# A change to a kernel

A Trainium2 kernel in raw Bass. Each change is traced through the code before it is run; then its result is given, and at the end why.

## The inputs

From the reference program:

~~~python
kernel_name = 'mk_dlrm_tower_d1_rec_r8_75e179'
~~~

The reference program's inputs, by name, type and shape:

~~~text
dense_ctx: float32 [2048, 16]
ids: int32 [2048, 40]
tbl_0: float32 [12500, 32]
tbl_1: float32 [125000, 32]
tbl_2: float32 [1000, 32]
tbl_3: float32 [1000, 32]
tbl_4: float32 [1250, 32]
tbl_5: float32 [1250, 32]
tbl_6: float32 [125000, 32]
tbl_7: float32 [1250, 32]
tbl_8: float32 [1250, 32]
tbl_9: float32 [1250, 32]
tbl_10: float32 [1250, 32]
tbl_11: float32 [12500, 32]
tbl_12: float32 [1000, 32]
tbl_13: float32 [1250, 32]
tbl_14: float32 [125000, 32]
tbl_15: float32 [1250, 32]
tbl_16: float32 [1250, 32]
tbl_17: float32 [1000, 32]
tbl_18: float32 [1250, 32]
tbl_19: float32 [1000, 32]
tbl_20: float32 [12500, 32]
tbl_21: float32 [12500, 32]
tbl_22: float32 [125000, 32]
tbl_23: float32 [12500, 32]
tbl_24: float32 [1000, 32]
tbl_25: float32 [1250, 32]
tbl_26: float32 [1250, 32]
tbl_27: float32 [125000, 32]
tbl_28: float32 [125000, 32]
tbl_29: float32 [12500, 32]
tbl_30: float32 [125000, 32]
tbl_31: float32 [1250, 32]
tbl_32: float32 [1000, 32]
tbl_33: float32 [1000, 32]
tbl_34: float32 [1000, 32]
tbl_35: float32 [1000, 32]
tbl_36: float32 [1000, 32]
tbl_37: float32 [1000, 32]
tbl_38: float32 [1000, 32]
tbl_39: float32 [1000, 32]
W_top1: float32 [32, 512]
b_top1: float32 [512]
W_top2: float32 [512, 256]
b_top2: float32 [256]
W_top3: float32 [256, 1]
L0_rec_W: float32 [780, 32, 32]
L0_rec_dense_w: float32 [780, 16]
L0_rec_dense_b: float32 [16]
L0_rec_gamma: float32 [16]
L0_rec_beta: float32 [16]
~~~

## The kernel

This version passes the check below. Parts that the changes do not touch are left out, as marked.

~~~python
import concourse.bass as bass
import concourse.mybir as mybir
from concourse.alu_op_type import AluOpType as ALU
from contextlib import ExitStack
F32 = mybir.dt.float32
F32R = mybir.dt.float32r
I32 = mybir.dt.int32
BF16 = mybir.dt.bfloat16
FP16 = mybir.dt.float16
ACT = mybir.ActivationFunctionType
AX = mybir.AxisListType
FIELDS, EMB, DENSE, BATCH = 40, 32, 16, 2048
LN_EPS = 1e-3
SLOTS = 4
GROUPS = FIELDS // SLOTS
CB = 256
BT = CB // 128
CHUNKS = BATCH // CB
GATHERS = SLOTS * BT
HID1, HID2 = 512, 256
M1, M2 = HID1 // 128, HID2 // 128
TILE = SLOTS * EMB
DIAG_B = 9 * EMB
PICK_STEPS = 2
PICKS = PICK_STEPS * SLOTS
PICK_ROWS = 1000
PICK_P = 125
PICK_V = PICK_ROWS // PICK_P
PARTS = 3
TILES = BATCH // 128
WSTAGE = 850
STAGE = 4 * WSTAGE
# ... lines 33 to 36 left out
    for step in range(GROUPS):
# ... lines 38 to 42 left out
BATCHES = batches_of_chunk()
NB = len(BATCHES)
W_WIDTH = {"full": SLOTS * TILE, "diag": 2 * (TILE + DIAG_B)}
W_START = [sum(W_WIDTH[b[0]] for b in BATCHES[:n]) for n in range(NB + 1)]
W_COLS = W_START[-1]
PIECES = W_COLS // STAGE
assert PIECES * STAGE == W_COLS and NB == 50
DIAG_WINDOW = {1: 0, 2: 2, 3: 5}
DIAG_SOURCE = {1: 3, 2: 1, 3: 2}
def first_batch(step):
    return min([n for n, b in enumerate(BATCHES) if b[3] == step], default=None)
def last_batch(step):
# ... lines 55 to 91 stand in the diff
    return min(PIECES, -(-W_START[b + 1] // STAGE) + 1)
def tower(nc, ids, pick_ids, iota, scratch, dense_ctx, tables, w_pairs, dense_w, dense_b, gamma, beta, eye, group_sum,
          w1, b1, w2, b2, w3, out):
    order = position_order()
    ctx = ExitStack()
    with ctx:
        def sb(name, shape, dt=F32):
            return ctx.enter_context(nc.sbuf_tensor(name, shape, dt))
        def sem(name):
            return ctx.enter_context(nc.semaphore(name))
        w_stack = sb("w_stack", [128, W_COLS], F32R)
# ... lines 103 to 105 left out
        dw = sb("dw", [128, NB * SLOTS, DENSE])
        index = sb("index", [128, (GROUPS - PICK_STEPS) * GATHERS], I32)
        x_rows = sb("x_rows", [128, GROUPS, BT, TILE])
        x_halves = sb("x_halves", [128, 2, BT * SLOTS, 2, 2, EMB])
        x_stack = sb("x_stack", [128, 2, SLOTS, CB], F32R)
        x_cols = sb("x_cols", [128, 2 * GROUPS, CB])
        u = sb("u", [128, U_RING, SLOTS, CB])
        ident = sb("ident", [128, 128])
        gsum = sb("gsum", [128, DENSE])
        ones = sb("ones", [1, 128])
        db_row = sb("db_row", [1, DENSE])
        gamma_b = sb("gamma_b", [128, DENSE])
        beta_b = sb("beta_b", [128, DENSE])
        w1_sb = sb("w1_sb", [2 * DENSE, HID1])
        w2_sb = sb("w2_sb", [128, M1, HID2])
        w3_sb = sb("w3_sb", [128, M2])
# ... lines 122 to 127 stand in the diff
        ln_sq = sb("ln_sq", [128, BT, DENSE])
        ln_var = sb("ln_var", [128, BT])
        ln_ve = sb("ln_ve", [128, BT])
        ln_root = sb("ln_root", [128, BT])
        ln_rstd = sb("ln_rstd", [128, BT])
        ln_z = sb("ln_z", [128, BT, DENSE])
        ln_g = sb("ln_g", [128, BT, DENSE])
        z_rows = sb("z_rows", [128, BT, 2 * DENSE])
        z_cols = sb("z_cols", [2 * DENSE, CB])
        hid = w_raw[:, :, :].rearrange("p a n -> p (a n)")
# ... lines 138 to 145 stand in the diff
        parts = pool_cols[:, 0:n_parts // 2].bitcast(BF16).rearrange("p (t v s e) -> p t v s e", t=PICKS, v=PICK_V, s=PARTS)
        pick_table = pool_cols[:, n_parts // 2:n_parts // 2 + PICKS * PICK_V * EMB].rearrange(
            "p (t v e) -> p t v e", t=PICKS, v=PICK_V)
        one_hot = [u[0:PICK_P, i, :, :].rearrange("p a n -> p (a n)").bitcast(BF16) for i in range(U_RING)]
        halves_flat = x_halves[:, :, :, :, :, :].rearrange("p s g a h e -> p (s g a h e)")
        pick_ids_sb = halves_flat[0:PICKS, 0:BATCH].bitcast(I32)
        wide_ids = [halves_flat[:, i * BATCH // 2:(i + 1) * BATCH // 2].bitcast(FP16) for i in range(2)]
# ... lines 153 to 167 stand in the diff
        w_in = sem("w_in")
        dw_in, ident_in, mlp_in = sem("dw_in"), sem("ident_in"), sem("mlp_in")
        gather_turn = sem("gather_turn")
# ... lines 171 to 177 stand in the diff
        x_hi, x_lo, x_dup = sem("x_hi"), sem("x_lo"), sem("x_dup")
        cols_tp, stack_tp = sem("cols_tp"), sem("stack_tp")
        cols_ok, stack_ok = sem("cols_ok"), sem("stack_ok")
        t_ok, u_ok, summed = sem("t_ok"), sem("u_ok"), sem("summed")
        h_out = sem("h_out")
# ... lines 183 to 194 stand in the diff
        def _(pool):
            def gather(c, step):
                if step == PICK_STEPS:
                    pool.wait_ge(index_hi, 16 * (c + 1))
# ... lines 199 to 205 stand in the diff
                    for bt in range(BT):
                        n = (step - PICK_STEPS) * GATHERS + r * BT + bt
                        pool.indirect_dma_start(
                            x_rows[:, step, bt, r * EMB:(r + 1) * EMB], None, table,
                            bass.IndirectOffsetOnAxis(ap=index[:, n:n + 1], axis=0),
                        ).then_inc(gathered[step], 16)
# ... lines 212 to 217 left out
        def _(sp):
            half = (INDEX_SPLIT - PICK_STEPS) * GATHERS
            def load_indices(c, lo):
                if not isinstance(c, int) or c > 0:
                    for step in range(INDEX_SPLIT, GROUPS) if lo else range(PICK_STEPS, INDEX_SPLIT):
                        sp.wait_ge(gathered[step], rows_in(c - 1, step))
                src = ids[bass.ds(c, 1)].rearrange("a p n -> p (a n)")
                sp.dma_start(index[:, lo * half:(lo + 1) * half],
                             src[:, lo * half:(lo + 1) * half]).then_inc(index_lo if lo else index_hi, 16)
            def load_piece(n):
                sp.dma_start(w_raw[:, n % 2, :], w_pairs[n]).then_inc(staged[n % 2], 16)
            def copy_piece(n):
                sp.wait_ge(w_lo, n + 1)
                if n == PIECES - 1:
                    sp.wait_ge(wide_ok, 4 * PICKS)
                for quarter in range(4):
                    at = n * STAGE + quarter * WSTAGE
                    for part in range(4):
                        half_of = w_high if part < 2 else w_low
                        sp.dma_start(w_stack[part * EMB:(part + 1) * EMB, at:at + WSTAGE].bitcast(F32),
                                     half_of[quarter * EMB:(quarter + 1) * EMB, :].bitcast(F32)).then_inc(w_in, 16)
                if n + 2 < PIECES:
# ... lines 240 to 246 stand in the diff
            sp.dma_start(pick_ids_sb, pick_ids).then_inc(pick_ids_in, 16)
            sp.dma_start(ident[:, :], eye).then_inc(ident_in, 16)
            for t in range(PICKS):
                sp.dma_start(pick_table[:, t], tables[pick_field(t)].rearrange("(p v) e -> p v e", v=PICK_V))\
                  .then_inc(tables_in, 16)
                if t == 0:
                    sp.dma_start(iota_sb[:, :], iota).then_inc(iota_in, 16)
# ... lines 254 to 261 stand in the diff
                                 picked[:, t % 2, chunk * BT:(chunk + 1) * BT, :]).then_inc(stored[t % 2], 16)
                if t in PIECE_AFTER:
                    copy_piece(PIECE_AFTER[t])
            for i in range(2):
# ... lines 266 to 278 stand in the diff
                for step in range(PICK_STEPS):
                    load_picked(c, step)
        @block.scalar
        def _(act):
            def split_piece(n):
# ... lines 284 to 286 left out
                nc.scalar.activation(w_high[:, :], w_raw[:, n % 2, :], ACT.Copy).then_inc(w_hi, 1)
            def widen_ids(t):
                if t >= 2:
                    act.wait_ge(hot, PICK_V * (t - 1))
                for k in range(4):
                    act.wait_ge(wide_mm, 4 * t + k + 1)
                    nc.scalar.activation(wide_ids[t % 2][:, k * 512:(k + 1) * 512],
                                         wide_ps[:, (k % 2) * 512:(k % 2 + 1) * 512], ACT.Copy).then_inc(wide_ok, 1)
            def split_table(t):
                act.wait_ge(tables_in, 16 * PICKS)
# ... lines 297 to 331 stand in the diff
                   .then_inc(dense_in, 16)
            def norm_root(c):
# ... lines 334 to 355 stand in the diff
                for b in range(NB):
                    if before is None:
                        while pieces < pieces_before(b):
                            split_piece(pieces)
                            pieces += 1
                    elif b == HSUM_AT:
                        sums_out(before)
                        load_dense(before)
                    if before is not None and b == ROOT_AT:
# ... lines 365 to 391 stand in the diff
            nc.scalar.activation(select_r, ident[0:PICKS, 0:PICKS].unsqueeze(2).to_broadcast([PICKS, PICKS, 128]),
                                 ACT.Copy).then_inc(ids_ok, 1)
            act.wait_ge(ids_ok, 2)
# ... lines 395 to 408 stand in the diff
            with act.Fori(1, CHUNKS - 1) as c:
                chunk(c, c % 2, c - 1, c + 1)
            chunk(CHUNKS - 1, (CHUNKS - 1) % 2, CHUNKS - 2, None)
            sums_out(CHUNKS - 1)
            load_dense(CHUNKS - 1)
            norm_root(CHUNKS - 1)
            for n in range(MLP_STEPS):
                mlp_step(CHUNKS - 1, n)
            act.wait_ge(y_out, 16 * CHUNKS)
        @block.vector
        def _(dve):
            def split_piece(n):
                dve.wait_ge(w_hi, n + 1)
                nc.vector.tensor_tensor(w_low[:, :], w_raw[:, n % 2, :], w_high[:, :], ALU.subtract).then_inc(w_lo, 1)
            def split_table(t):
                dve.wait_ge(part_h, t + 1)
                nc.vector.tensor_tensor(part_rest[:, t % 2], pick_table[:, t], parts[:, t, :, 0, :],
                                        ALU.subtract).then_inc(part_hr, 1)
            def low_part(t):
                dve.wait_ge(part_m, t + 1)
                nc.vector.tensor_tensor(parts[:, t, :, 2, :], part_rest[:, t % 2], parts[:, t, :, 1, :],
                                        ALU.subtract).then_inc(part_l, 1)
            def one_hots(t, v):
                n = t * PICK_V + v
                if n >= U_RING:
                    dve.wait_ge(hot_used, n - U_RING + 1)
# ... lines 435 to 449 stand in the diff
            def multiply(c, b, parity):
                kind, q, k, step = BATCHES[b]
# ... lines 452 to 483 stand in the diff
                    op = nc.vector.tensor_reduce(ln_var[:, :], ln_sq[:, :, :], AX.X, ALU.add)
                elif n == 5:
                    op = nc.vector.tensor_scalar(ln_ve[:, :], ln_var[:, :], 1.0 / DENSE, LN_EPS, ALU.mult, ALU.add)
# ... lines 487 to 496 left out
            def chunk(c, parity, before, after):
                pieces = FIRST_PIECES
                for b in range(NB):
                    if before is None:
                        while pieces < pieces_before(b):
                            split_piece(pieces)
                            pieces += 1
# ... lines 504 to 515 stand in the diff
            low_part(0)
            for t in range(PICKS):
                dve.wait_ge(wide_ok, 4 * (t + 1))
                for v in range(PICK_V):
# ... lines 520 to 536 stand in the diff
            for n in range(LN_OPS):
# ... lines 538 to 677 stand in the diff
def pair_layout():
    out = []
    for b, (kind, q, k, _) in enumerate(BATCHES):
# ... lines 681 to 685 left out
        else:
            for g in range(2):
# ... lines 688 to 690 left out
                for s in (1, 2, 3):
                    at = w + TILE + (DIAG_WINDOW[s] + s) * EMB
# ... lines 693 to 695 left out
def kernel(**inputs):
# ... lines 697 to 705 left out
    dense_w = np.zeros((SLOTS, NB * SLOTS, DENSE), np.float32)
    for col, tile, slot, i, j in pair_layout():
# ... lines 708 to 711 left out
        dense_w[slot, tile] = dense_in[pair]
# ... lines 713 to 716 left out
    data = {
# ... lines 718 to 728 left out
        "group_sum": np.tile(np.eye(32, DENSE, dtype=np.float32), (SLOTS, 1)),
# ... lines 730 to 747 left out
~~~

## The check

Each version is built for the chip and then run in the instruction-level simulator with its race detector on. The run must end, and the outputs must be finite and agree with the reference within bounds. A version can fail by a data race, a semaphore race, a deadlock, NaN or inf, wrong values, a read of memory that it has not written, or a refusal by the build. The simulator fills memory that was never written with NaN and refuses most reads of bytes that still belong to an earlier tile.

## Change 1, to the kernel above

~~~diff
--- before.py
+++ after.py
@@ -55,37 +55,41 @@
     if step % 2 == 0:
         return first_batch(step + 1)
     return max(n for n, b in enumerate(BATCHES) if b[3] == step)
-U_RING = 3
-def u_previous(b):
-    slot = b % U_RING
+T_RING = 3
+U_RING = 4
+def slot_age(b, ring):
     n = b - 1
-    while (n % NB) % U_RING != slot:
+    while (n % NB) % ring != b % ring:
         n -= 1
     return b - n
-def places():
-    prep, tp = {}, {}
-    for step in range(2, GROUPS + 2):
-        own = [n for n, b in enumerate(BATCHES) if b[3] == min(step - 1, GROUPS - 1)]
-        a = own[0] + len(own) // 2 - 1
-        if step == GROUPS:
-            a = own[0] + 1
-        if step == GROUPS + 1:
-            a = own[-1] - 3
-        prep.setdefault(a, []).append(step)
-        tp.setdefault(own[-1] if step == GROUPS + 1 else min(a + 2, own[-1]), []).append(step)
-    return prep, tp
-PREP_AT, TP_AT = places()
+PREP = {2: (None, None, None, 0, 1), 3: (0, 0, 1, 2, 3), 4: (1, 2, 4, 5, 6), 5: (4, 5, 7, 8, 9),
+        6: (8, 10, 12, 13, 14), 7: (13, 15, 16, 18, 19), 8: (20, 22, 23, 25, 26), 9: (27, 29, 30, 32, 33),
+        10: (35, 37, 38, 41, 42), 11: (39, 40, 43, 49, 49), 12: (44, 45, 46, None, None)}
+HI, LO, COLS, STACK0, STACK1 = range(5)
+MLP_KINDS = [("rows", 0)] + [("turn", 0)] + [("layer1", m) for m in range(M1)] \
+    + [("layer2", m) for m in range(2 * M2)] + [("layer3", 0)]
+MLP_STEPS = len(MLP_KINDS)
+MLP_AT = dict(zip((10, 27, 29, 31, 34, 35, 36, 37, 39, 40, 43), range(MLP_STEPS)))
+HSUM_AT = 3
+LN_OPS = 10
+ROOT_OP = 5
+LN_AT = {12 + n + (2 if n > ROOT_OP else 0): n for n in range(LN_OPS)}
+ROOT_AT = 12 + ROOT_OP + 1
 INDEX_SPLIT = (PICK_STEPS + GROUPS) // 2
-HSUM_AT = 1
 PIECE_AFTER = {1: 0, 3: 1, 5: 2, 7: 3}
 FIRST_PIECES = len(PIECE_AFTER)
-MLP_STEPS = 2 + M1 + M2 + 1
-MLP_AT = {3: 0, 18: 1, **{20 + 2 * m: 2 + m for m in range(M1 + M2 + 1)}}
-LN_OPS = 10
-ROOT_OP = 5
-LN_AT = {5 + n + (2 if n > ROOT_OP else 0): n for n in range(LN_OPS)}
-ROOT_AT = 5 + ROOT_OP + 1
-assert max(MLP_AT) < NB - 2
+assert len(MLP_AT) == MLP_STEPS and max(LN_AT) < 27
+def steps_at(b, what):
+    return [step for step, at in sorted(PREP.items()) if at[what] == b]
+def side_uses(with_mlp, with_next):
+    out = []
+    for b in range(NB):
+        if with_mlp and b in MLP_AT:
+            out.append(("mlp", MLP_AT[b]))
+        out += [("stack", step, half) for half in (0, 1) for step in steps_at(b, STACK0 + half)
+                if step < GROUPS or with_next]
+        out += [("cols", step) for step in steps_at(b, COLS) if step < GROUPS or with_next]
+    return out
 def pick_field(t):
     return position_order()[SLOTS * (GROUPS - 1 - t // SLOTS) + t % SLOTS]
 def pieces_before(b):
@@ -122,6 +126,7 @@
         b1_sb = sb("b1_sb", [128, M1])
         b2_sb = sb("b2_sb", [128, M2])
         h_sums = sb("h_sums", [128, CB])
+        h_rows = sb("h_rows", [128, BT, DENSE])
         ln_sum = sb("ln_sum", [128, BT])
         ln_mean = sb("ln_mean", [128, BT])
         ln_cent = sb("ln_cent", [128, BT, DENSE])
@@ -138,8 +143,9 @@
         hid1 = hid[:, 0:M1 * CB].rearrange("p (m n) -> p m n", m=M1)
         hid2 = hid[:, M1 * CB:(M1 + M2) * CB].rearrange("p (m n) -> p m n", m=M2)
         y_row = sb("y_row", [1, CB])
-        picked = sb("picked", [128, 2, TILES, EMB])
-        part_rest = sb("part_rest", [PICK_P, 2, PICK_V, EMB])
+        picked = w2_sb[:, :, :].rearrange("p a n -> p (a n)").rearrange("p (i t e) -> p i t e", i=2, t=TILES)
+        part_rest = x_rows[0:PICK_P, 0:PICK_STEPS, :, :].rearrange("p i b n -> p i (b n)").rearrange(
+            "p i (v e) -> p i v e", v=PICK_V)
         iota_sb = sb("iota_sb", [128, PICK_V])
         pool_cols = x_cols[0:PICK_P, :, :].rearrange("p a n -> p (a n)")
         n_parts = PICKS * PICK_V * PARTS * EMB
@@ -153,15 +159,12 @@
         ids_r = w_stack[0:PICKS, W_COLS - BATCH:W_COLS]
         select_r = w_stack[0:PICKS, W_COLS - BATCH - PICKS * 128:W_COLS - BATCH].rearrange("k (t m) -> k t m", t=PICKS)
         assert BATCH + PICKS * 128 <= STAGE
-        t_ps = ctx.enter_context(nc.psum_tensor("t_ps", [128, 2, SLOTS, CB], F32))
-        stack_ps = ctx.enter_context(nc.psum_tensor("stack_ps", [128, SLOTS, CB], F32))
-        mlp_bank = ctx.enter_context(nc.psum_tensor("mlp_bank", [128, 512], F32))
+        t_ps = ctx.enter_context(nc.psum_tensor("t_ps", [128, T_RING, SLOTS, CB], F32))
+        side_ps = ctx.enter_context(nc.psum_tensor("side_ps", [128, 512], F32))
         h_ps = ctx.enter_context(nc.psum_tensor("h_ps", [128, 512], F32))
-        cols_ps = stack_ps[:, 0, :]
-        mlp_ps = mlp_bank[:, 0:CB]
-        picks_ps = t_ps[:, :, :, :].rearrange("p a r n -> p (a r n)").rearrange("p (k n) -> p k n", k=4)
+        picks_ps = t_ps[:, 0:2, :, :].rearrange("p a r n -> p (a r n)").rearrange("p (k n) -> p k n", k=4)
         picks_ps = picks_ps[:, :, 0:4 * PARTS * EMB].rearrange("p k (t s e) -> p k t s e", t=4, s=PARTS)
-        wide_ps = stack_ps[:, :, :].rearrange("p r n -> p (r n)")
+        wide_ps = t_ps[:, 2, :, :].rearrange("p r n -> p (r n)")
         index_hi, index_lo = sem("index_hi"), sem("index_lo")
         gathered = [sem(f"gathered{s}") for s in range(GROUPS)]
         staged = [sem(f"staged{i}") for i in range(2)]
@@ -171,7 +174,7 @@
         pick_ids_in, tables_in, iota_in = sem("pick_ids_in"), sem("tables_in"), sem("iota_in")
         ids_ok, wide_mm, wide_ok = sem("ids_ok"), sem("wide_mm"), sem("wide_ok")
         part_h, part_hr, part_m, part_l = sem("part_h"), sem("part_hr"), sem("part_m"), sem("part_l")
-        hot, hot_used, pick_sum = sem("hot"), sem("hot_used"), sem("pick_sum")
+        hot, hot_used, pick_high, pick_add, pick_sum = sem("hot"), sem("hot_used"), sem("pick_high"), sem("pick_add"), sem("pick_sum")
         stored = [sem(f"stored{i}") for i in range(2)]
         dense_in, y_out = sem("dense_in"), sem("y_out")
         w_hi, w_lo = sem("w_hi"), sem("w_lo")
@@ -183,12 +186,20 @@
         memset_ok = sem("memset_ok")
         mlp_mm, mlp_act, ln_op, root = sem("mlp_mm"), sem("mlp_act"), sem("ln_op"), sem("root")
         block = ctx.enter_context(nc.Block())
+        small = [(gsum[:, :], group_sum), (db_row[:, :], dense_b), (gamma_b[:, :], gamma.to_broadcast([128, DENSE])),
+                 (beta_b[:, :], beta.to_broadcast([128, DENSE])), (w1_sb[:, :], w1),
+                 (w2_sb[:, :, :], w2.rearrange("(k p) n -> p k n", p=128)),
+                 (w3_sb[:, :], w3), (b1_sb[:, :], b1), (b2_sb[:, :], b2)]
         def batch_no(c, b):
             return c * NB + b + 1
         def group_no(c, step):
             return c * GROUPS + step + 1
+        def stack_no(c, step, half):
+            return 2 * (c * GROUPS + step) + half + 1
         def mlp_no(c, n):
             return c * MLP_STEPS + n + 1
+        def first(c):
+            return isinstance(c, int) and c == 0
         def rows_in(c, step):
             return 16 * (c + 1) * (1 if step < PICK_STEPS else GATHERS)
         @block.gpsimd
@@ -199,7 +210,7 @@
                 if step == INDEX_SPLIT:
                     pool.wait_ge(index_lo, 16 * (c + 1))
                 if not isinstance(c, int):
-                    pool.wait_ge(stack_tp, group_no(c - 1, step))
+                    pool.wait_ge(stack_tp, stack_no(c - 1, step, 1))
                     pool.sem_inc(gather_turn, 1)
                 for r in range(SLOTS):
                     table = tables[order[SLOTS * (GROUPS - 1 - step) + r]]
@@ -240,7 +251,7 @@
                     load_piece(n + 2)
             def load_picked(c, step):
                 if not isinstance(c, int) or c > 0:
-                    sp.wait_ge(stack_tp, group_no(c - 1, step))
+                    sp.wait_ge(stack_tp, stack_no(c - 1, step, 1))
                 src = scratch[bass.ds(c, 1), step].rearrange("a p n -> p (a n)")
                 sp.dma_start(x_rows[:, step, :, :].rearrange("p b n -> p (b n)"), src).then_inc(gathered[step], 16)
             load_indices(0, 0)
@@ -254,8 +265,11 @@
             load_indices(0, 1)
             load_piece(0)
             load_piece(1)
+            for s in range(SLOTS):
+                sp.dma_start(dw[s * EMB:(s + 1) * EMB, :, :],
+                             dense_w[s:s + 1].to_broadcast([EMB, NB * SLOTS, DENSE])).then_inc(dw_in, 16)
             for t in range(PICKS):
-                sp.wait_ge(pick_sum, t + 1)
+                sp.wait_ge(pick_sum, 2 * (t + 1))
                 for chunk in range(CHUNKS):
                     dst = scratch[chunk, t // SLOTS].rearrange("p (b n) -> p b n", b=BT)
                     sp.dma_start(dst[:, :, (t % SLOTS) * EMB:(t % SLOTS + 1) * EMB],
@@ -266,13 +280,15 @@
                 sp.wait_ge(stored[i], 16 * CHUNKS * PICKS // 2)
             for step in range(PICK_STEPS):
                 load_picked(0, step)
-            for n in range(FIRST_PIECES, PIECES):
+            load_indices(1, 0)
+            copy_piece(FIRST_PIECES)
+            for step in range(PICK_STEPS):
+                load_picked(1, step)
+            load_indices(1, 1)
+            for n in range(FIRST_PIECES + 1, PIECES):
                 copy_piece(n)
-            for c in range(1, 2):
-                load_indices(c, 0)
-                load_indices(c, 1)
-                for step in range(PICK_STEPS):
-                    load_picked(c, step)
+            for dst, src in small:
+                sp.dma_start(dst, src).then_inc(mlp_in, 16)
             with sp.Fori(2, CHUNKS) as c:
                 load_indices(c, 0)
                 load_indices(c, 1)
@@ -297,35 +313,43 @@
                 nc.scalar.activation(parts[:, t, :, 0, :], pick_table[:, t], ACT.Copy).then_inc(part_h, 1)
                 act.wait_ge(part_hr, t + 1)
                 nc.scalar.activation(parts[:, t, :, 1, :], part_rest[:, t % 2], ACT.Copy).then_inc(part_m, 1)
-            def halves(c, step, parity):
+            def high_picked(t):
+                act.wait_ge(hot_used, PICK_V * (t + 1))
+                if t >= 2:
+                    act.wait_ge(stored[t % 2], 16 * CHUNKS * (t // 2))
+                own = picked[:, t % 2].rearrange("p (k t) e -> p k t e", k=4)
+                for i in range(2):
+                    ks = slice(2 * i, 2 * i + 2)
+                    nc.scalar.activation(own[:, ks], picks_ps[:, ks, :, 0, :], ACT.Copy).then_inc(pick_high, 1)
+            def high_half(c, step):
                 own = x_halves[:, step % 2]
-                q_rows = x_rows[:, step, :, :].rearrange("p b (s e) -> p (b s) e", e=EMB)
-                act.wait_ge(gathered[step], rows_in(c, step))
-                if not isinstance(c, int) or c * GROUPS + step >= 2:
-                    act.wait_ge(stack_tp, group_no(c, step) - 2)
+                rows = x_rows[:, step % GROUPS, :, :].rearrange("p b (s e) -> p (b s) e", e=EMB)
+                act.wait_ge(gathered[step % GROUPS], rows_in(c + step // GROUPS, step % GROUPS))
+                if not first(c) or step >= 2:
+                    act.wait_ge(stack_tp, stack_no(c, step - 2, 1))
                 nc.scalar.activation(own[:, :, :, 0, :].bitcast(F32R),
-                                     q_rows.unsqueeze(2).to_broadcast([128, BT * SLOTS, 2, EMB]),
+                                     rows.unsqueeze(2).to_broadcast([128, BT * SLOTS, 2, EMB]),
                                      ACT.Copy).then_inc(x_hi, 1)
-                act.wait_ge(cols_tp, group_no(c, step))
-                nc.scalar.activation(
-                    x_cols[:, bass.ds(parity * GROUPS + GROUPS - 1 - step, 1), :].rearrange("p a n -> p (a n)"),
-                    cols_ps, ACT.Copy).then_inc(cols_ok, 1)
+            def low_again(c, step):
+                own = x_halves[:, step % 2]
                 act.wait_ge(x_lo, group_no(c, step))
                 nc.scalar.activation(own[:, :, 1, 1, :].bitcast(F32R), own[:, :, 0, 1, :].bitcast(F32R),
                                      ACT.Copy).then_inc(x_dup, 1)
-            def stack(c, step):
-                act.wait_ge(stack_tp, group_no(c, step))
-                if step >= 2:
-                    act.wait_ge(t_ok, batch_no(c, last_batch(step - 2)))
-                elif not isinstance(c, int) or c > 0:
-                    act.wait_ge(t_ok, batch_no(c - 1, last_batch(GROUPS - 2 + step)))
-                nc.scalar.activation(x_stack[:, step % 2], stack_ps[:, :, :], ACT.Copy).then_inc(stack_ok, 1)
+            def cols_out(c, step, parity):
+                block_no = (parity if step < GROUPS else 1 - parity) * GROUPS + GROUPS - 1 - step % GROUPS
+                act.wait_ge(cols_tp, group_no(c, step))
+                nc.scalar.activation(x_cols[:, bass.ds(block_no, 1), :].rearrange("p a n -> p (a n)"),
+                                     side_ps[:, 0:CB], ACT.Copy).then_inc(cols_ok, 1)
+            def stack_out(c, step, half):
+                act.wait_ge(stack_tp, stack_no(c, step, half))
+                if half == 0:
+                    if step in (GROUPS, GROUPS + 1) or 2 <= step < GROUPS:
+                        act.wait_ge(t_ok, batch_no(c, last_batch(step - 2)))
+                nc.scalar.activation(x_stack[:, step % 2, 2 * half:2 * half + 2, :],
+                                     side_ps[:, :].rearrange("p (r n) -> p r n", r=2), ACT.Copy).then_inc(stack_ok, 1)
             def sums_out(c):
                 act.wait_ge(summed, batch_no(c, NB - 1))
-                for g in range(SLOTS):
-                    last = nc.scalar.activation(h_sums[32 * g:32 * g + DENSE, :],
-                                                h_ps[32 * g:32 * g + DENSE, 0:CB], ACT.Copy)
-                    last.then_inc(h_out, 1)
+                nc.scalar.activation(h_sums[:, :], h_ps[:, 0:CB], ACT.Copy).then_inc(h_out, 1)
             def load_dense(c):
                 act.dma_start(z_rows[:, :, DENSE:2 * DENSE],
                               dense_ctx[bass.ds(c, 1)].rearrange("a (b p) n -> p (a b) n", p=128))\
@@ -334,22 +358,24 @@
                 act.wait_ge(ln_op, c * LN_OPS + ROOT_OP + 1)
                 nc.scalar.activation(ln_root[:, :], ln_ve[:, :], ACT.Sqrt).then_inc(root, 1)
             def mlp_step(c, n):
-                if n == 0:
-                    return
+                kind, m = MLP_KINDS[n]
                 act.wait_ge(mlp_mm, mlp_no(c, n))
-                if n == 1:
-                    nc.scalar.activation(z_cols[:, :], mlp_ps[0:2 * DENSE, :], ACT.Copy).then_inc(mlp_act, 1)
-                elif n < 2 + M1:
-                    m = n - 2
-                    nc.scalar.activation(hid1[:, m, :], mlp_ps, ACT.Relu, bias=b1_sb[:, m:m + 1])\
-                      .then_inc(mlp_act, 1)
-                elif n < 2 + M1 + M2:
-                    m = n - 2 - M1
-                    nc.scalar.activation(hid2[:, m, :], mlp_ps, ACT.Relu, bias=b2_sb[:, m:m + 1])\
-                      .then_inc(mlp_act, 1)
+                if kind == "rows":
+                    op = nc.scalar.activation(h_rows[:, :, :], side_ps[:, 0:BT * DENSE]
+                                              .rearrange("p (b d) -> p b d", d=DENSE), ACT.Copy)
+                elif kind == "turn":
+                    op = nc.scalar.activation(z_cols[:, :], side_ps[0:2 * DENSE, 0:CB], ACT.Copy)
+                elif kind == "layer1":
+                    op = nc.scalar.activation(hid1[:, m, :], side_ps[:, 0:CB], ACT.Relu, bias=b1_sb[:, m:m + 1])
+                elif kind == "layer2":
+                    at = m % 2 * 128
+                    op = nc.scalar.activation(hid2[:, m // 2, at:at + 128], side_ps[:, 0:128], ACT.Relu,
+                                              bias=b2_sb[:, m // 2:m // 2 + 1])
                 else:
-                    nc.scalar.activation(y_row[:, :], mlp_ps[0:1, :], ACT.Copy).then_inc(mlp_act, 1)
-                    act.wait_ge(mlp_act, (MLP_STEPS - 1) * (c + 1))
+                    op = nc.scalar.activation(y_row[:, :], side_ps[0:1, 0:CB], ACT.Copy)
+                op.then_inc(mlp_act, 1)
+                if kind == "layer3":
+                    act.wait_ge(mlp_act, mlp_no(c, n))
                     act.dma_start(out[bass.ds(c, 1), :], y_row[:, :]).then_inc(y_out, 16)
             def chunk(c, parity, before, after):
                 pieces = FIRST_PIECES
@@ -365,27 +391,19 @@
                         norm_root(before)
                     if before is not None and b in MLP_AT:
                         mlp_step(before, MLP_AT[b])
-                    for step in PREP_AT.get(b, []):
-                        if step < GROUPS:
-                            halves(c, step, parity)
-                        elif after is not None:
-                            halves(after, step - GROUPS, 1 - parity)
-                    for step in TP_AT.get(b, []):
-                        if step < GROUPS:
-                            stack(c, step)
-                        elif after is not None:
-                            stack(after, step - GROUPS)
+                    for half in (0, 1):
+                        for step in steps_at(b, STACK0 + half):
+                            if step < GROUPS or after is not None:
+                                stack_out(c, step, half)
+                    for step in steps_at(b, HI):
+                        if step < GROUPS or after is not None:
+                            high_half(c, step)
+                    for step in steps_at(b, COLS):
+                        if step < GROUPS or after is not None:
+                            cols_out(c, step, parity)
+                            low_again(c, step)
                 if before is not None:
                     act.wait_ge(y_out, 16 * (before + 1))
-            small = [(gsum[:, :], group_sum), (db_row[:, :], dense_b), (gamma_b[:, :], gamma.to_broadcast([128, DENSE])),
-                     (beta_b[:, :], beta.to_broadcast([128, DENSE])), (w1_sb[:, :], w1),
-                     (w2_sb[:, :, :], w2.rearrange("(k p) n -> p k n", p=128)),
-                     (w3_sb[:, :], w3), (b1_sb[:, :], b1), (b2_sb[:, :], b2)]
-            for s in range(SLOTS):
-                act.dma_start(dw[s * EMB:(s + 1) * EMB, :, :],
-                              dense_w[s:s + 1].to_broadcast([EMB, NB * SLOTS, DENSE])).then_inc(dw_in, 16)
-            for dst, src in small:
-                act.dma_start(dst, src).then_inc(mlp_in, 16)
             act.wait_ge(pick_ids_in, 16)
             nc.scalar.activation(ids_r, pick_ids_sb, ACT.Copy).then_inc(ids_ok, 1)
             act.wait_ge(ident_in, 16)
@@ -395,14 +413,23 @@
             split_table(0)
             widen_ids(0)
             for t in range(PICKS):
+                if t >= 1:
+                    high_picked(t - 1)
                 if t + 1 < PICKS:
                     split_table(t + 1)
                     widen_ids(t + 1)
                 if t in PIECE_AFTER:
                     split_piece(PIECE_AFTER[t])
+            high_picked(PICKS - 1)
             for step in range(2):
-                halves(0, step, 0)
-                stack(0, step)
+                high_half(0, step)
+                cols_out(0, step, 0)
+                low_again(0, step)
+                for half in (0, 1):
+                    stack_out(0, step, half)
+            high_half(0, 2)
+            cols_out(0, 2, 0)
+            low_again(0, 2)
             chunk(0, 0, None, 1)
             act.wait_ge(mlp_in, 16 * len(small))
             act.wait_ge(memset_ok, 2)
@@ -435,15 +462,20 @@
                 nc.vector.tensor_scalar(one_hot[n % U_RING], wide_ids[t % 2][0:PICK_P, :],
                                         iota_sb[0:PICK_P, v:v + 1], None, ALU.is_equal).then_inc(hot, 1)
             def sum_parts(t):
-                dve.wait_ge(hot_used, PICK_V * (t + 1))
-                if t >= 2:
-                    dve.wait_ge(stored[t % 2], 16 * CHUNKS * (t // 2))
                 own = picked[:, t % 2].rearrange("p (k t) e -> p k t e", k=4)
-                nc.vector.tensor_reduce(own, picks_ps.rearrange("p k t s e -> p k t e s"), AX.X, ALU.add)\
-                  .then_inc(pick_sum, 1)
+                for i in range(2):
+                    ks = slice(2 * i, 2 * i + 2)
+                    dve.wait_ge(pick_high, 2 * t + i + 1)
+                    nc.vector.tensor_tensor(own[:, ks], own[:, ks], picks_ps[:, ks, :, 1, :],
+                                            ALU.add).then_inc(pick_add, 1)
+                for i in range(2):
+                    ks = slice(2 * i, 2 * i + 2)
+                    dve.wait_ge(pick_add, 2 * t + i + 1)
+                    nc.vector.tensor_tensor(own[:, ks], own[:, ks], picks_ps[:, ks, :, 2, :],
+                                            ALU.add).then_inc(pick_sum, 1)
             def lo_half(c, step):
                 own = x_halves[:, step % 2]
-                rows = x_rows[:, step, :, :].rearrange("p b (s e) -> p (b s) e", e=EMB)
+                rows = x_rows[:, step % GROUPS, :, :].rearrange("p b (s e) -> p (b s) e", e=EMB)
                 dve.wait_ge(x_hi, group_no(c, step))
                 nc.vector.tensor_tensor(own[:, :, 0, 1, :].bitcast(F32R), rows,
                                         own[:, :, 0, 0, :].bitcast(F32R), ALU.subtract).then_inc(x_lo, 1)
@@ -452,32 +484,31 @@
                 dve.wait_ge(t_ok, batch_no(c, b))
                 if b == first_batch(step):
                     dve.wait_ge(cols_ok, group_no(c, step))
-                if not isinstance(c, int) or c * NB + b >= U_RING:
-                    dve.wait_ge(summed, batch_no(c, b) - u_previous(b))
+                if not first(c) or b >= U_RING:
+                    dve.wait_ge(summed, batch_no(c, b) - slot_age(b, U_RING))
                 if kind == "full":
                     x = x_cols[:, bass.ds(parity * GROUPS + k, 1), :].to_broadcast([128, SLOTS, CB])
-                    nc.vector.tensor_tensor(u[:, b % U_RING], t_ps[:, b % 2], x, ALU.mult).then_inc(u_ok, 1)
+                    nc.vector.tensor_tensor(u[:, b % U_RING], t_ps[:, b % T_RING], x, ALU.mult).then_inc(u_ok, 1)
                 else:
                     x = x_cols[:, bass.ds(parity * GROUPS + q, 2), :].unsqueeze(2).to_broadcast([128, 2, 2, CB])
                     nc.vector.tensor_tensor(u[:, b % U_RING].rearrange("p (g a) n -> p g a n", a=2),
-                                            t_ps[:, b % 2].rearrange("p (g a) n -> p g a n", a=2),
+                                            t_ps[:, b % T_RING].rearrange("p (g a) n -> p g a n", a=2),
                                             x, ALU.mult).then_inc(u_ok, 1)
-            h_rows = mlp_ps[:, 0:BT * DENSE].rearrange("p (b d) -> p b d", d=DENSE)
             def over_rows(ap):
                 return ap.unsqueeze(1).to_broadcast([128, BT, DENSE])
             def over_dense(ap):
                 return ap.unsqueeze(2).to_broadcast([128, BT, DENSE])
             def norm_op(c, n):
                 if n == 0:
-                    dve.wait_ge(mlp_mm, mlp_no(c, 0))
+                    dve.wait_ge(mlp_act, mlp_no(c, 0))
                 else:
                     dve.wait_ge(ln_op, c * LN_OPS + n)
                 if n == 0:
-                    op = nc.vector.tensor_reduce(ln_sum[:, :], h_rows, AX.X, ALU.add)
+                    op = nc.vector.tensor_reduce(ln_sum[:, :], h_rows[:, :, :], AX.X, ALU.add)
                 elif n == 1:
                     op = nc.vector.tensor_scalar(ln_mean[:, :], ln_sum[:, :], 1.0 / DENSE, None, ALU.mult)
                 elif n == 2:
-                    op = nc.vector.tensor_tensor(ln_cent[:, :, :], h_rows, over_dense(ln_mean[:, :]), ALU.subtract)
+                    op = nc.vector.tensor_tensor(ln_cent[:, :, :], h_rows[:, :, :], over_dense(ln_mean[:, :]), ALU.subtract)
                 elif n == 3:
                     op = nc.vector.tensor_tensor(ln_sq[:, :, :], ln_cent[:, :, :], ln_cent[:, :, :], ALU.mult)
                 elif n == 4:
@@ -504,12 +535,10 @@
                     multiply(c, b, parity)
                     if before is not None and b in LN_AT:
                         norm_op(before, LN_AT[b])
-                    for step in PREP_AT.get(b, []):
-                        if step < GROUPS:
+                    for step in steps_at(b, LO):
+                        if step < GROUPS or after is not None:
                             lo_half(c, step)
-                        elif after is not None:
-                            lo_half(after, step - GROUPS)
-            nc.vector.memset(h_sums[:, :], 0.0).then_inc(memset_ok, 1)
+            nc.vector.memset(h_ps[:, 0:CB], 0.0).then_inc(memset_ok, 1)
             nc.vector.memset(ones[:, :], 1.0).then_inc(memset_ok, 1)
             dve.wait_ge(iota_in, 16)
             split_table(0)
@@ -520,17 +549,17 @@
                     one_hots(t, v)
                     if v == 1 and t >= 1:
                         sum_parts(t - 1)
-                    if v == 2 and t + 1 < PICKS:
+                    if v == 0 and t + 1 < PICKS:
                         split_table(t + 1)
-                    if v == 5 and t + 1 < PICKS:
+                    if v == 4 and t + 1 < PICKS:
                         low_part(t + 1)
                 if t in PIECE_AFTER:
                     split_piece(PIECE_AFTER[t])
             sum_parts(PICKS - 1)
-            for step in range(2):
+            for step in range(3):
                 lo_half(0, step)
             chunk(0, 0, None, 1)
-            dve.wait_ge(mlp_in, 16 * 9)
+            dve.wait_ge(mlp_in, 16 * len(small))
             with dve.Fori(1, CHUNKS - 1) as c:
                 chunk(c, c % 2, c - 1, c + 1)
             chunk(CHUNKS - 1, (CHUNKS - 1) % 2, CHUNKS - 2, None)
@@ -538,140 +567,162 @@
                 norm_op(CHUNKS - 1, n)
         @block.tensor
         def _(pe):
+            def side_free(c, uses, n):
+                if n > 0:
+                    use = uses[n - 1]
+                    if use[0] == "cols":
+                        pe.wait_ge(cols_ok, group_no(c, use[1]))
+                    elif use[0] == "stack":
+                        pe.wait_ge(stack_ok, stack_no(c, use[1], use[2]))
+                    else:
+                        pe.wait_ge(mlp_act, mlp_no(c - 1, use[1]))
             def transpose_rows(c, step):
-                pe.wait_ge(gathered[step], rows_in(c, step))
-                if not isinstance(c, int) or c * GROUPS + step >= 1:
-                    pe.wait_ge(stack_ok, group_no(c, step) - 1)
+                pe.wait_ge(gathered[step % GROUPS], rows_in(c + step // GROUPS, step % GROUPS))
                 for bt in range(BT):
-                    last = nc.tensor.transpose(cols_ps[:, bt * 128:(bt + 1) * 128], x_rows[:, step, bt, :], ident[:, :])
+                    last = nc.tensor.transpose(side_ps[:, bt * 128:(bt + 1) * 128], x_rows[:, step % GROUPS, bt, :],
+                                               ident[:, :])
                 last.then_inc(cols_tp, 1)
-            def transpose_halves(c, step):
+            def transpose_halves(c, step, half):
                 pe.wait_ge(x_dup, group_no(c, step))
-                pe.wait_ge(cols_ok, group_no(c, step))
-                for r in range(SLOTS):
+                for r in (0, 1):
                     for bt in range(BT):
-                        rows = x_halves[:, step % 2, bt * SLOTS + r].rearrange("p a h e -> p (a h e)")
-                        last = nc.tensor.transpose(stack_ps[:, r, bt * 128:(bt + 1) * 128], rows, ident[:, :])
+                        rows = x_halves[:, step % 2, bt * SLOTS + 2 * half + r].rearrange("p a h e -> p (a h e)")
+                        at = r * CB + bt * 128
+                        last = nc.tensor.transpose(side_ps[:, at:at + 128], rows, ident[:, :])
                 last.then_inc(stack_tp, 1)
             def products(c, b, w_ready):
                 kind, q, k, step = BATCHES[b]
                 if w_ready:
                     pe.wait_ge(w_in, 256 * w_ready)
                 if b == first_batch(step):
-                    pe.wait_ge(stack_ok, group_no(c, step))
-                if not isinstance(c, int) or c * NB + b >= 2:
-                    pe.wait_ge(u_ok, batch_no(c, b) - 2)
+                    pe.wait_ge(stack_ok, stack_no(c, step, 1))
+                if not first(c) or b >= T_RING:
+                    pe.wait_ge(u_ok, batch_no(c, b) - slot_age(b, T_RING))
                 w = W_START[b]
                 if kind == "full":
                     for r in range(SLOTS):
-                        last = nc.tensor.matmul(t_ps[:, b % 2, r], w_stack[:, w + r * TILE:w + (r + 1) * TILE],
+                        last = nc.tensor.matmul(t_ps[:, b % T_RING, r], w_stack[:, w + r * TILE:w + (r + 1) * TILE],
                                                 x_stack[:, step % 2, r], start=True, stop=True)
                 else:
                     for g, group_step in enumerate((step, step - 1)):
                         own = x_stack[:, group_step % 2]
-                        nc.tensor.matmul(t_ps[:, b % 2, 2 * g], w_stack[:, w:w + TILE], own[:, 0],
+                        nc.tensor.matmul(t_ps[:, b % T_RING, 2 * g], w_stack[:, w:w + TILE], own[:, 0],
                                          start=True, stop=True)
                         for slot in (1, 2, 3):
                             at = w + TILE + DIAG_WINDOW[slot] * EMB
-                            last = nc.tensor.matmul(t_ps[:, b % 2, 2 * g + 1], w_stack[:, at:at + TILE],
+                            last = nc.tensor.matmul(t_ps[:, b % T_RING, 2 * g + 1], w_stack[:, at:at + TILE],
                                                     own[:, DIAG_SOURCE[slot]], start=slot == 1, stop=slot == 3)
                         w += TILE + DIAG_B
                 last.then_inc(t_ok, 1)
             def sums(c, b):
                 pe.wait_ge(u_ok, batch_no(c, b))
                 if b == 0 and (not isinstance(c, int) or c > 0):
-                    pe.wait_ge(h_out, SLOTS * c)
+                    pe.wait_ge(h_out, c)
                 for r in range(SLOTS):
                     last = nc.tensor.matmul(h_ps[32 * r:32 * r + DENSE, 0:CB], dw[:, b * SLOTS + r, :],
                                             u[:, b % U_RING, r], start=b == 0, stop=b == NB - 1)
                 last.then_inc(summed, 1)
             def mlp_step(c, n):
-                if n >= 2:
-                    pe.wait_ge(mlp_act, (MLP_STEPS - 1) * c + n - 1)
-                if n == 0:
-                    pe.wait_ge(h_out, SLOTS * (c + 1))
+                kind, m = MLP_KINDS[n]
+                if n >= 1:
+                    pe.wait_ge(mlp_act, mlp_no(c, n - 1))
+                if kind == "rows":
+                    pe.wait_ge(h_out, c + 1)
                     for bt in range(BT):
-                        dst = mlp_ps[:, bt * DENSE:(bt + 1) * DENSE]
+                        dst = side_ps[:, bt * DENSE:(bt + 1) * DENSE]
                         nc.tensor.matmul(dst, h_sums[:, bt * 128:(bt + 1) * 128], gsum[:, :], start=True, stop=False)
                         last = nc.tensor.matmul(dst, ones[:, :], db_row[:, :], start=False, stop=True)
-                elif n == 1:
+                elif kind == "turn":
                     pe.wait_ge(ln_op, (c + 1) * LN_OPS)
                     pe.wait_ge(dense_in, 16 * (c + 1))
                     for bt in range(BT):
-                        last = nc.tensor.transpose(mlp_ps[0:2 * DENSE, bt * 128:(bt + 1) * 128],
+                        last = nc.tensor.transpose(side_ps[0:2 * DENSE, bt * 128:(bt + 1) * 128],
                                                    z_rows[:, bt, :], ident[:, :])
-                elif n < 2 + M1:
-                    m = n - 2
-                    last = nc.tensor.matmul(mlp_ps, w1_sb[:, m * 128:(m + 1) * 128], z_cols[:, :],
+                elif kind == "layer1":
+                    last = nc.tensor.matmul(side_ps[:, 0:CB], w1_sb[:, m * 128:(m + 1) * 128], z_cols[:, :],
                                             start=True, stop=True)
-                elif n < 2 + M1 + M2:
-                    m = n - 2 - M1
+                elif kind == "layer2":
+                    at = m % 2 * 128
                     for k in range(M1):
-                        last = nc.tensor.matmul(mlp_ps, w2_sb[:, k, m * 128:(m + 1) * 128], hid1[:, k, :],
-                                                start=k == 0, stop=k == M1 - 1)
+                        last = nc.tensor.matmul(side_ps[:, 0:128], w2_sb[:, k, m // 2 * 128:(m // 2 + 1) * 128],
+                                                hid1[:, k, at:at + 128], start=k == 0, stop=k == M1 - 1)
                 else:
                     for k in range(M2):
-                        last = nc.tensor.matmul(mlp_ps[0:1, :], w3_sb[:, k:k + 1], hid2[:, k, :],
+                        last = nc.tensor.matmul(side_ps[0:1, 0:CB], w3_sb[:, k:k + 1], hid2[:, k, :],
                                                 start=k == 0, stop=k == M2 - 1)
                 last.then_inc(mlp_mm, 1)
             def chunk(c, before, after):
+                uses = side_uses(before is not None, after is not None)
+                n = 0
+                if before is None:
+                    pe.wait_ge(cols_ok, group_no(0, 2))
+                else:
+                    pe.wait_ge(stack_ok, stack_no(c, 1, 1))
                 for b in range(NB):
                     products(c, b, -(-W_START[b + 1] // STAGE) if before is None else 0)
                     if b % 2:
-                        for behind in (3, 2):
+                        for behind in (4, 3):
                             if b >= behind:
                                 sums(c, b - behind)
                             elif before is not None:
                                 sums(before, NB + b - behind)
                     if before is not None and b in MLP_AT:
+                        side_free(c, uses, n)
                         mlp_step(before, MLP_AT[b])
-                    for step in PREP_AT.get(b, []):
-                        if step < GROUPS:
+                        n += 1
+                    for half in (0, 1):
+                        for step in steps_at(b, STACK0 + half):
+                            if step < GROUPS or after is not None:
+                                side_free(c, uses, n)
+                                transpose_halves(c, step, half)
+                                n += 1
+                    for step in steps_at(b, COLS):
+                        if step < GROUPS or after is not None:
+                            side_free(c, uses, n)
                             transpose_rows(c, step)
-                        elif after is not None:
-                            transpose_rows(after, step - GROUPS)
-                    for step in TP_AT.get(b, []):
-                        if step < GROUPS:
-                            transpose_halves(c, step)
-                        elif after is not None:
-                            transpose_halves(after, step - GROUPS)
-            def spread_ids(t):
-                for k in range(4):
+                            n += 1
+                assert n == len(uses)
+            def spread_ids(t, ks):
+                for k in ks:
                     if 4 * t + k >= 2:
                         pe.wait_ge(wide_ok, 4 * t + k - 1)
                     nc.tensor.matmul(wide_ps[:, (k % 2) * 512:(k % 2 + 1) * 512], select_r[:, t, :],
                                      ids_r[:, k * 512:(k + 1) * 512], start=True, stop=True).then_inc(wide_mm, 1)
             def pick(t):
                 pe.wait_ge(part_l, t + 1)
-                if t >= 1:
-                    pe.wait_ge(pick_sum, t)
                 for v in range(PICK_V):
                     n = t * PICK_V + v
                     pe.wait_ge(hot, n + 1)
                     rows = parts[:, t, v].rearrange("p s e -> p (s e)")
                     for i in range(TILES):
+                        if v == 0 and t >= 1 and i % (TILES // 2) == 0:
+                            pe.wait_ge(pick_sum, 2 * t - 1 + i // (TILES // 2))
                         last = nc.tensor.matmul(picks_ps[:, i // 4, i % 4].rearrange("p s e -> p (s e)"),
                                                 one_hot[n % U_RING][:, i * 128:(i + 1) * 128], rows,
                                                 start=v == 0 and i % 4 == 0, stop=v == PICK_V - 1 and i % 4 == 3)
                     last.then_inc(hot_used, 1)
+                    if v in (2, 5) and t + 1 < PICKS:
+                        spread_ids(t + 1, (0, 1) if v == 2 else (2, 3))
             pe.wait_ge(ids_ok, 2)
-            for t in range(2):
-                spread_ids(t)
+            spread_ids(0, range(4))
             for t in range(PICKS):
                 pick(t)
-                if t + 2 < PICKS:
-                    spread_ids(t + 2)
             for step in range(2):
                 transpose_rows(0, step)
-                transpose_halves(0, step)
+                pe.wait_ge(cols_ok, group_no(0, step))
+                transpose_halves(0, step, 0)
+                pe.wait_ge(stack_ok, stack_no(0, step, 0))
+                transpose_halves(0, step, 1)
+                pe.wait_ge(stack_ok, stack_no(0, step, 1))
+            transpose_rows(0, 2)
             pe.wait_ge(dw_in, 16 * SLOTS)
+            pe.wait_ge(memset_ok, 2)
             chunk(0, None, 1)
-            pe.wait_ge(mlp_in, 16 * 9)
-            pe.wait_ge(memset_ok, 2)
+            pe.wait_ge(mlp_in, 16 * len(small))
             with pe.Fori(1, CHUNKS - 1) as c:
                 chunk(c, c - 1, c + 1)
             chunk(CHUNKS - 1, CHUNKS - 2, None)
-            for b in (NB - 2, NB - 1):
+            for b in range(NB - 3, NB):
                 sums(CHUNKS - 1, b)
             for n in range(MLP_STEPS):
                 mlp_step(CHUNKS - 1, n)
~~~

### Trace

1. The diff, hunk by hunk.
- Schedule: U_RING 3→4, new T_RING=3, `slot_age`, the PREP table, MLP_KINDS (11 steps), LN_AT, `side_uses`.
- Buffers: `h_rows` is added. `picked` becomes a view of `w2_sb`, and `part_rest` a view of `x_rows` steps 0-1.
- PSUM: `t_ps` gets three slots, `side_ps` replaces the stack and MLP banks, and `wide_ps` moves to t_ps slot 2.
- Semaphores: `pick_high`, `pick_add`, two `pick_sum` per t, two `stack_tp`/`stack_ok` per step, one `h_out` per chunk.
- SP: dw and the small loads move here, and chunk-1 loads go between pieces.
- ACT: `high_picked`, split `halves`, `sums_out` as one copy of all 128 partitions.
- DVE: two-stage pick sums, memset of `h_ps`.
- PE: `side_free`, sums lagging by 3 and 4, ids spread inside `pick`.

2. Space. PSUM: 3·4·256·4 = 12288 B is six banks, plus side and h, eight in all. SBUF: u grows 4096 B and h_rows 128 B, while picked gives back 4096 B and part_rest 2048 B, so the total shrinks. Views: w2_sb has 4·256 = 1024 columns = 2·16·32. An x_rows step has 256 = 8·32. Both fit.

3. Can w2 or x_rows be written while its alias is live? `small` is sent after `sp.wait_ge(stored[i], 16 * CHUNKS * PICKS // 2)`, so all stores have landed. `load_picked(0, step)` sits behind the same wait. Stores follow `pick_sum`, which follows every pick, hence `part_l`. Gathers write steps 2 and up only. Closed.

4. Pick pipeline, t=1. PE waits pick_sum ≥ 1 before banks 0-1 and ≥ 2 at i=8 before banks 2-3. sum_parts(0) raises it to 1 and 2. ACT reads banks 2-3 while DVE reads banks 0-1; DVE reaches banks 2-3 only at pick_high 2. The second add waits pick_add, so the in-place read follows a completed write. Each DVE add has one PSUM input, which is legal.

5. Is there a cycle among these? DVE at t, v=0 needs part_h t+2, from ACT after high_picked(t-1), which needs hot_used 8t. PE finishes pick(t-1) with hots already issued. Its ids at v=5 need wide_ok 4t+1 (k=2), given by widen_ids(t), whose hot wait 8(t-1) is met. The `stored` wait for t-1 concerns t-3, whose SP stores need only older sums and older pieces. At SP t=1, copy_piece(0) needs w_lo 1, given at the end of DVE t=1. At t=7 ACT's high_picked(7) waits hot_used 64. No cycle.

6. Do the wide banks collide? Matmul 4t+k waits wide_ok 4t+k-1, the copy of the same bank's previous content. Chunk 0's first t_ps write follows gathered[0], hence stored and pick_sum 16; slot 2 follows wide_ok 32 through hot. Closed.

7. Ring ages. T_RING: b=0 gives 2 (48%3=0), b=1 gives 2, b=2 gives 5 (47), b=3 gives 3. U_RING: b=0 gives 2 (48), b=1 gives 2 (49), b=2 gives 6 (46), b=3 gives 6 (47), b=4 gives 4. Each names the real last user.
PE at b=1 issues sums 47 and 48, releasing multiply(c,0). At b=3 products need u_ok(c,0), then sums 49 and sums(c,0). products(c,4) needs u_ok(c,1), released by sum 49. Middle: products(24) needs multiply 21, which needs sum 17, issued at PE b=21. The tail runs 47, 48, 49. No cycle.

8. h_ps. sums(c,0) waits h_out ≥ c, raised once by `sums_out(before)` at ACT b=3 after summed(49), which PE issues just before. Now ACT reads all 128 partitions. Who writes rows 16-31 of each quadrant? `nc.vector.memset(h_ps[:, 0:CB], 0.0)`; both PE and ACT wait memset_ok 2. Does start=True at b=0 destroy the zeros? The Trainium skill's PSUM page says first_mm clears bits and leaves unwritten bytes' data. Later accumulating matmuls name 16 partitions only, so the zeros stay, and group_sum is zero there as well.

9. Batch layout. 45 full batches (10 groups in pairs) plus 5 diagonal ones make 50, so steps 1..9 should start at 0, 2, 4, 8, 12, 18, 24, 32, 40. `last_batch` of an even step returns `first_batch(step + 1)`, so a diagonal batch is presumably first; the builder lines are left out. Stack copies end at 1, 3, 6, 9, 14, 19, 26, 33 for steps 2..9, each before its first use at 2, 4, 8, 12, 18, 24, 32, 40. The t_ok waits name 0, 1, 4, 7, 12, 17, 24, 31, each at or before the copy's b. Steps 10 and 11 wait 40 and 49, at b=41 and 49. Nothing waits on a later product.

10. x_halves. Step 3 at b=0 waits stack_tp for step 1, done in the prologue or the previous b=49. Step 4 at b=1 waits step 2's second half, which PE also issues at b=1 without needing the new half. Step 12 at b=44 waits step 10, b=42. LO follows HI, COLS with `low_again` follows LO, and STACK0 follows COLS in every row. DVE lo at b=0 is behind multiply(c,0), released by sum 48 before PE's b=1 transposes. Closed.

11. side_ps has a single slot. PE order at one b is mlp, stack half 0, half 1, cols. `side_uses` and ACT follow the same order. The first use of chunk c waits stack_ok(c,1,1), the previous chunk's use at b=49; chunk 0 waits cols_ok(0,2). What guards the tail's "rows" step? It only waits h_out 8, but ACT raises that after waiting mlp_act for layer3 of chunk 6. Ordered.

12. MLP. 1+1+4+4+1 = 11 steps, as many as the keys. Rows at 10, norm ops 12-17, root 18, ops 20-23, turn at 27. layer2 reads `hid1[:, k, at:at + 128]` and writes the matching half of hid2. mlp_no counts 11 per chunk. y_out is awaited at each chunk end before y_row is reused.

13. x_cols. Steps 10-12 go to the other parity, last read by chunk c-1, whose multiplies PE has passed through u_ok. cols_ok for first batches 4, 8, 12, 18 is raised at 1, 4, 7, 12.

14. SP order. W_COLS = 45·512 + 5·832 = 27200, eight pieces. copy_piece(4) waits a split near b=19, and its predecessor `load_indices(1, 0)` waits only chunk-0 gathers. load_picked(1, ·) waits stack_tp 2 and 4 from the prologue and is needed at b=35. gather(1,2), needed at b=44, has index_hi 32 and stack_tp(0,2,1). `small` follows piece 7, split at about b=37, and is awaited after chunk 0. In SP's loop load_picked(2,1) waits the b=49 stack of chunk 0, needed in chunk 1. No cycle, and each full-count wait on `gathered` precedes the next round's increments.

15. Weighing. No fault was met. The riskiest new access is ACT's read of h_ps rows 16-31, closed by the DVE memset with the memset_ok waits; next is the single side bank, closed by `side_free`. The left-out batch builder and gather loop leave some doubt. The forecast is a pass.

Verdict before the run: it passes the check (chance of passing: 83 in 100).

### Result

The version deadlocked.

~~~text
DeadlockException: Deadlock detected!
simulate(): machine quiescent with 23 timeline(s) still parked — deadlock:
  core 0 I-1686: parked on SemWait { wait: SyncWait { sync_type: semaphore, id: 154, ant_name: Some("ln_op"), wait_mode: sem_ge_imm, wait_value: Some(76), wait_reg: None }, receive_overhead_ns: 8 }
  core 0 I-2787: parked on SemWait { wait: SyncWait { sync_type: semaphore, id: 153, ant_name: Some("mlp_act"), wait_mode: sem_ge_imm, wait_value: Some(78), wait_reg: None }, receive_overhead_ns: 7 }
[cut]
~~~

## Trying a fix

The printed part of the cut message has two waits that fit the tail. I-1686 wants ln_op 76 = 7 * 10 + 5 + 1, the wait in ACT's norm_root(7). I-2787 wants mlp_act 78 = 7 * 11 + 0 + 1, which norm_op(7, 0) on DVE and the "turn" step on PE both ask for. Only ACT's mlp_step(7, 0) raises it, by copying the rows into h_rows. The tail calls norm_root(CHUNKS - 1) before that step, so ACT awaits DVE and DVE awaits ACT. Change 1 set this off by making step 0 an ACT copy and moving `norm_op` to `mlp_act`; it left the tail's order. Inside `chunk`, rows at b=10 precede the root at b=18. The tail must copy rows before the root; restoring the DVE read of PSUM would undo the change.

~~~diff
--- before.py
+++ after.py
@@ -439,6 +439,7 @@
             sums_out(CHUNKS - 1)
             load_dense(CHUNKS - 1)
+            mlp_step(CHUNKS - 1, 0)
             norm_root(CHUNKS - 1)
-            for n in range(MLP_STEPS):
+            for n in range(1, MLP_STEPS):
                 mlp_step(CHUNKS - 1, n)
             act.wait_ge(y_out, 16 * CHUNKS)
~~~

ACT now waits mlp_mm 78, which PE raises after h_out 8, then raises mlp_act 78. DVE runs ops 0 to 5 and raises ln_op 76, the root follows, and steps 1 to 10 keep their order, with 11 increments in all. The stop in the last chunk's tail suggests that the earlier schedule completes. No buffer or count changes. A wrong value or a race reported only at the end could still have been hidden. Chance of passing: 92 in 100.

The patched version passed the check.

The pass confirms that moving ACT's "rows" copy ahead of `norm_root` in the tail ends the deadlock, with no later fault reported by the check; the patched version was not run on a chip. The patch cures the fault and adds no wait or increment. It gives up no part of the change, and no overlap, since the root cannot start before those rows exist. `norm_root` must stand after step 0 and before step 1, whose PE part waits for all ten norm ops of the chunk.

## Why change 1 failed

An engine's wait holds back everything behind it in its own stream, so the increment that would satisfy it must not depend on anything further down. This comes from the code's semaphore counts and ACT's program order. Before the change, ACT returned at n == 0 and DVE read the PSUM rows after `mlp_mm`. A chip would likely hang too: the Trainium skill's page on debugging hangs lists unsatisfiable semaphore waits.

The trace in hindsight. Step 12 followed "Rows at 10, norm ops 12-17, root 18", which is the order inside `chunk` and holds there. Step 11 looked at the tail only for the side bank. No step ran ACT's tail, which stands in the printed kernel and is untouched by the diff.

The hunk to set against it is the one that removes `if n == 0:` with its `return`, read together with `norm_op`'s new first wait. Step 15's "No fault was met" rests on that gap, and its forecast of a pass was wrong.

Step 14's "near b=19" is slightly off. On step 9's presumed layout, 19 batches with three diagonals come to 10688 columns, past 10200, while 18 come to 10176, so the split falls at b=18. That does not affect the result.

To carry over. When a change makes one engine produce what another formerly took straight from PSUM, rerun every caller of the steps involved, the unrolled tail outside the diff included, and check that the new producer stands before any wait on its consumer's results.
